# A change to a kernel

A Trainium2 kernel in raw Bass. Each change is traced through the code before it is run; then its result is given, and at the end why.

## The inputs

The reference program's inputs, by name, type and shape:

~~~text
x: float32 [2, 2048, 512]
ctx_2048: float32 [2, 77, 1024]
mask_BxS2_ik0: int32 [2, 77]
L0_attn_Wq: float32 [512, 512]
L0_attn_Wkv_short: float32 [512, 1024]
L0_attn_Wkv_long: float32 [512, 1024]
L0_attn_Wo: float32 [512, 512]
L0_attn_mix_weight: float32 []
L0_attn_decay_factor: float32 []
L0_xattn_b: float32 [1]
L0_ffn_w_gate: float32 [1408, 512]
L0_ffn_w_up: float32 [1408, 512]
L0_ffn_w_down: float32 [512, 1408]
~~~

## The kernel

This version passes the check below. Parts that the changes do not touch are left out, as marked.

~~~python
from contextlib import ExitStack
import concourse.bass as bass
from concourse import mybir
F32 = mybir.dt.float32
F16 = mybir.dt.float16
I32 = mybir.dt.int32
U32 = mybir.dt.uint32
ALU = mybir.AluOpType
ACT = mybir.ActivationFunctionType
AX = mybir.AxisListType
P = 128
B, L, H = 2, 2048, 512
NH, HD = 16, 32
KT = H // P
BANK = 512
EPS = 1e-5
class Rises:
    def __init__(self, sem, per_pass, step=1, credit=0):
        self.sem, self.per_pass, self.step, self.credit = sem, per_pass, step, credit
    def at(self, n, k):
        return n * (self.per_pass * self.step) + (self.credit * self.per_pass + k) * self.step
    def before(self, n, k):
        return self.at(n, k) - self.per_pass * self.step
def wait_apart(eng, rises, value, passed):
    eng.wait_ge(rises.sem, value)
    eng.sem_inc(passed, 1)
# ... lines 27 to 30 left out
FF = 1408
FT = FF // P
FP4 = 16
ROUNDER = 1.5 * 2.0 ** 22
EXPONENT = 0x7F800000
SHADE = 1.0 - 2.0 ** -24
# ... lines 37 to 39 left out
class Quantiser:
    steps = 9
    def __init__(self, nc, dve, links, scratch):
        self.nc, self.dve, self.links, self.scratch, self.k = nc, dve, links, scratch, 0
    def start_pass(self, links_before=0):
        self.k = links_before
    def __call__(self, n, src, dst, width, done):
        nc, dve, sig = self.nc, self.dve, self.links
        blocks = width // FP4
# ... lines 49 to 52 left out
        def link(ins):
            ins.then_inc(sig.sem, 1)
            self.k += 1
            dve.wait_ge(sig.sem, sig.at(n, self.k))
# ... lines 57 to 60 left out
        link(nc.vector.tensor_scalar(m.bitcast(U32), t.bitcast(U32), EXPONENT, None, ALU.bitwise_and))
        link(nc.vector.tensor_scalar(m, m, 1.0, ROUNDER, ALU.max, ALU.mult))
        link(nc.vector.tensor_tensor(t, t, m, ALU.add))
        link(nc.vector.tensor_tensor(t, t, m, ALU.subtract))
        last = nc.vector.tensor_tensor(by16(dst), by16(t), wide(scale), ALU.mult)
        last.then_inc(done.sem, 1)
def prepare(nc, mix_weight, decay_factor, gates, kinkA, kinkB, pos_scr, first_loads):
    with ExitStack() as ctx:
        sb = lambda name, shape, dt: ctx.enter_context(nc.sbuf_tensor(name, shape, dt))
        sem = lambda name: ctx.enter_context(nc.semaphore(name))
        dist_i = sb("dist_int", [P, 2, P], I32)
        dist = sb("dist", [P, 2, P], F32)
        pos_i = sb("pos_int", [P, L // P], I32)
        pos = sb("pos", [P, 2, L // P], F32)
        pos16 = sb("pos_parts", [P, 8, L // P], F16)
        gate_in, gate_exp, counted = sem("c_gate_in"), sem("c_gate_exp"), sem("c_counted")
        linked, parts_done, stored = sem("c_linked"), sem("c_parts_done"), sem("c_stored")
        block = ctx.enter_context(nc.Block())
        @block.sync
        def _(sp):
            sp.dma_start(gates[:, 0:1], mix_weight.to_broadcast([P, 1])).then_inc(gate_in, 16)
            sp.dma_start(gates[:, 1:2], decay_factor.to_broadcast([P, 1])).then_inc(gate_in, 16)
            for dst, src, done in first_loads:
                sp.dma_start(dst, src).then_inc(done, 16)
            sp.wait_ge(parts_done, 1)
            sp.dma_start(pos_scr.rearrange("r (p i) -> p r i", p=P), pos16[:, :, :]).then_inc(stored, 16)
            sp.wait_ge(stored, 16)
        @block.gpsimd
        def _(pool):
            nc.gpsimd.iota(dist_i[:, 0, :], pattern=[[1, P]], base=0, channel_multiplier=-1).then_inc(counted, 1)
            nc.gpsimd.iota(dist_i[:, 1, :], pattern=[[-1, P]], base=0, channel_multiplier=1).then_inc(counted, 1)
            nc.gpsimd.iota(pos_i[:, :], pattern=[[1, L // P]], base=0, channel_multiplier=L // P).then_inc(counted, 1)
        @block.scalar
        def _(act):
            act.wait_ge(gate_in, 32)
            nc.scalar.activation(gates[:, 2:3], gates[:, 0:1], ACT.Exp, scale=-1.0).then_inc(gate_exp, 1)
        @block.vector
        def _(dve):
            done = [0]
            def link(ins):
                ins.then_inc(linked, 1)
                done[0] += 1
                dve.wait_ge(linked, done[0])
            dve.wait_ge(gate_exp, 1)
            link(nc.vector.tensor_scalar_add(gates[:, 2:3], gates[:, 2:3], 1.0))
            link(nc.vector.reciprocal(gates[:, 3:4], gates[:, 2:3]))
            link(nc.vector.tensor_scalar(gates[:, 4:5], gates[:, 3:4], -1.0, 1.0, ALU.mult, ALU.add))
            link(nc.vector.tensor_scalar(gates[:, 5:6], gates[:, 1:2], -1.0, 1.0, ALU.mult, ALU.add))
            link(nc.vector.tensor_scalar(gates[:, 6:7], gates[:, 5:6], -2.0, None, ALU.mult))
            dve.wait_ge(counted, 3)
            link(nc.vector.tensor_copy(dist[:, :, :], dist_i[:, :, :]))
            link(nc.vector.tensor_scalar(dist[:, :, :], dist[:, :, :], 0.0, gates[:, 6:7], ALU.max, ALU.mult))
            link(nc.vector.tensor_copy(kinkA[:, :], dist[:, 0, :]))
            link(nc.vector.tensor_copy(kinkB[:, 0, :], dist[:, 1, :]))
            link(nc.vector.tensor_tensor(kinkB[:, 1, :], dist[:, 1, :], kinkB[:, 0, :], ALU.subtract))
            link(nc.vector.tensor_copy(pos[:, 0, :], pos_i[:, :]))
            link(nc.vector.tensor_scalar(pos[:, 0, :], pos[:, 0, :], gates[:, 5:6], None, ALU.mult))
            link(nc.vector.tensor_copy(pos16[:, 0, :], pos[:, 0, :]))
            link(nc.vector.tensor_tensor(pos[:, 1, :], pos[:, 0, :], pos16[:, 0, :], ALU.subtract))
            link(nc.vector.tensor_copy(pos16[:, 1, :], pos[:, 1, :]))
            link(nc.vector.tensor_tensor(pos16[:, 2, :], pos[:, 1, :], pos16[:, 1, :], ALU.subtract))
            link(nc.vector.tensor_scalar(pos16[:, 3:6, :], pos16[:, 0:3, :], -1.0, None, ALU.mult))
            link(nc.vector.memset(pos16[:, 6, :], 1.0))
            nc.vector.memset(pos16[:, 7, :], -1.0).then_inc(parts_done, 1)
GROUP = 512
NG = L // GROUP
TG = GROUP // P
QKT = 3 * H // P
VT = 2 * TG
JOBS = 3
EXTRA = FT - B * NG
DOWN_TILES = (6, FT - 6)
JOB_WIDE = max(H, max(DOWN_TILES) * P)
JOB_AT = ((0, 3, 6, 9, 12, 14), (0, 3, 7, 12, 14, 16), (0, 3, 7))
JOB_TURNED = ((4, 7, 10, 13, 16, 18), (5, 8, 11, 15, 17, 19), (5, 8, 11))
MEASURE, NORM = 5, 9
UPSCALE = 64.0
PRODUCTS = ((0, 0), (0, 1), (1, 0))
def group_of(x, n):
    return x[bass.ds(n, 1), :, :].rearrange("o (t p) d -> p (o t) d", p=P)
def project(nc, x, w, weights, xg, x_in, qk_scr, v_scr, w_gate, w_up, w_down, wgu, wd_scr):
    with ExitStack() as ctx:
        sb = lambda name, shape, dt: ctx.enter_context(nc.sbuf_tensor(name, shape, dt))
        ps = lambda name, shape, dt: ctx.enter_context(nc.psum_tensor(name, shape, dt))
        sem = lambda name: ctx.enter_context(nc.semaphore(name))
        xT = sb("xn_T_parts", [P, 2, KT, 2, GROUP], F16)
        w_parts = sb("w_qkv_parts", [P, 2, KT, 5 * H], F16)
        parts = sb("qk_parts", [P, 4, 2, GROUP], F16)
# ... lines 149 to 158 left out
        rstd = sb("rstd_p", [P, TG], F32)
        eps = sb("eps_p", [P, 1], F32)
        tp = ps("transposed_p", [P, 2, BANK], F32)
        mm = ps("products_p", [P, 4, BANK], F32)
        wt = ps("w_turned_p", [P, 2 * BANK], F32)
        consts = sem("p_consts")
        ident0 = sem("p_ident0")
        passed = sem("p_passed")
        loaded = [Rises(s, 1, 16) for s in x_in]
        stat = Rises(sem("p_stat"), TG)
        aggr = Rises(sem("p_aggr"), TG)
        rooted = Rises(sem("p_rooted"), 1)
        inverted = Rises(sem("p_inverted"), 1)
# ... lines 172 to 177 left out
        product = Rises(sem("p_product"), QKT + VT, credit=1)
        hi_done = Rises(sem("p_hi"), QKT)
        lo_done = Rises(sem("p_lo"), QKT)
        vs_done = Rises(sem("p_vs"), TG, credit=1)
        vl_done = Rises(sem("p_vl"), TG, credit=1)
        stored = [Rises(sem(f"p_stored{i}"), QKT // 4, 16, credit=1) for i in range(4)]
        v_stored = [Rises(sem(f"p_v_stored{i}"), 1, 16, credit=1) for i in range(2)]
        raw_in = [Rises(sem(f"w_loaded{i}"), 1, 16) for i in range(3)]
        links = Rises(sem("w_linked"), JOBS * (Quantiser.steps - 1))
        quantised = Rises(sem("w_quantised"), JOBS)
        w_turned = Rises(sem("w_turned"), JOBS, credit=1)
        w_copied = Rises(sem("w_copied"), JOBS)
        w_copied_lo = Rises(sem("w_copied_lo"), JOBS)
# ... lines 191 to 197 left out
        def jobs(n, u, left):
# ... lines 199 to 202 left out
            return tiles
        def turned_to(kind, row, width, part):
            if kind == 2:
                return down_T[:, part, 0:width // P, :]
            return f16_parts(wgu[:, :, :, :])[:, 0:KT, kind, part, bass.ds(row * P, P)]
        def over_groups(eng, group):
            with nc.Fori(0, B * NG // 2 - 1, engines=[eng.engine], hint_back_edge=True) as m:
                for u in range(2):
                    group(m * 2 + u, u, 2)
            for u in range(2):
                group(B * NG - 2 + u, u, 1 - u)
        def bank_free(eng, n, j):
            k = j - 4
            if k < 0:
                t, a = divmod(k + VT, 2)
                s = (vs_done, vl_done)[a]
                eng.wait_ge(s.sem, s.before(n, t + 1))
            elif k < QKT:
                eng.wait_ge(lo_done.sem, lo_done.at(n, k + 1))
            else:
                t, a = divmod(k - QKT, 2)
                s = (vs_done, vl_done)[a]
                eng.wait_ge(s.sem, s.at(n, t + 1))
        @block.sync
        def _(sp):
            def load_job(n, u, left, k):
                _, row, src, first, width = jobs(n, u, left)[k]
                if k >= 3 or not isinstance(n, int) or n > 0:
                    sp.wait_ge(quantised.sem, quantised.at(n, count_before(n) + k - 2))
                sp.dma_start(raw[:, k % 3, 0:width], src[bass.ds(row * P, P), first * P:first * P + width])\
                    .then_inc(raw_in[k % 3].sem, 16)
            def after_product(n, u, left, m):
                for k in range(len(jobs(n, u, left))):
                    if m == min(JOB_AT[left][k] + 2, QKT + VT - 1):
                        if k + 3 < len(jobs(n, u, left)):
                            load_job(n, u, left, k + 3)
                        elif left:
                            load_job(n + 1, 1 - u, 2, k % 3)
                    if k == 2 and m == JOB_TURNED[left][k] + 2:
                        sp.wait_ge(w_copied_lo.sem, w_copied_lo.at(n, count_before(n) + 3))
                        first, count = u * DOWN_TILES[0], DOWN_TILES[u]
                        for part in range(2):
                            sp.dma_start(f16_parts(wd_scr)[:, first:first + count, part, bass.ds(n // 2 * P, P)],
                                         down_T[:, part, 0:count, :]).then_inc(down_stored.sem, 16)
            for k in range(3):
                load_job(0, 0, 2, k)
            def group(n, u, left):
                if left > 1:
                    sp.wait_ge(turned.sem, turned.at(n, KT))
                    sp.dma_start(xg[:, u, :, :], group_of(x, n + 2)).then_inc(loaded[u].sem, 16)
                for m in range(QKT):
                    sp.wait_ge(lo_done.sem, lo_done.at(n, m + 1))
                    sp.dma_start(qk_scr[m // KT, bass.ds(n // NG, 1), (m % KT) * P:(m % KT + 1) * P, :,
                                        bass.ds(n % NG, 1), :].rearrange("o p two u n -> (o p) (two u) n"),
                                 parts[:, m % 4, :, :]).then_inc(stored[m % 4].sem, 16)
                    after_product(n, u, left, m)
                for m in range(QKT, QKT + VT):
                    after_product(n, u, left, m)
                for a, done in ((0, vs_done), (1, vl_done)):
                    sp.wait_ge(done.sem, done.at(n, TG))
                    dst = v_scr[a, bass.ds(n // NG * NH, NH), :, bass.ds(n % NG * TG, TG), :]
                    sp.dma_start(dst.rearrange("h p k d -> p h (k d)"),
                                 v_heads[:, a, :, :, :].rearrange("p h k d -> p h (k d)")).then_inc(v_stored[a].sem, 16)
            over_groups(sp, group)
            for s in stored + v_stored:
                sp.wait_ge(s.sem, s.at(B * NG - 1, s.per_pass))
            sp.wait_ge(down_stored.sem, down_stored.at(B * NG - 1, 2))
        @block.gpsimd
        def _(pool):
            give_credit(pool, [copied, copied_lo, product, vs_done, vl_done, w_turned, down_stored] + stored + v_stored)
            nc.gpsimd.memset(ident[:, :], 0.0).then_inc(ident0, 1)
            pool.wait_ge(ident0, 1)
            nc.gpsimd.affine_select(out=ident[:, :], in_=ident[:, :], compare_op=ALU.not_equal, fill=1.0, base=0,
                                    pattern=[[-1, P]], channel_multiplier=1).then_inc(consts, 1)
            nc.gpsimd.memset(eps[:, :], EPS).then_inc(consts, 1)
        @block.vector
        def _(dve):
# ... lines 280 to 454 left out
KB = L // P
NQ = L // BANK
CHUNKS = KB * NQ
UNITS = 4
PASSES = B * NH // 2
PBUF = 8
TURN = 7
PARTS3 = 3 * HD
NPOS = 6
MROW = PARTS3 + NPOS
ASTEPS = 10
TURN_MAX = 10
INVERT = 6
WEIGH = 10
MIX = 11
BY_DMA = (0, 3, 6, 9, 12, 15)
BY_POOL = tuple(b for b in range(KB) if b not in BY_DMA)
ADDS = len(BY_POOL) - 1
POURS = len(BY_DMA)
COUNT_ADDED = KB + 4
COUNT_POURED = KB + 5
def adds_until(kb):
    return max(1, BY_POOL.index(kb))
def chunks_of(i):
    k = (i - ASTEPS) % KB * NQ
    return (1 if i < ASTEPS else 2), list(range(k, k + NQ))
EARLY = (KB - ASTEPS) * NQ
ROW_LOADS = UNITS + 6 * UNITS // 2
def attend(nc, qk_scr, v_scr, gates, kinkA, kinkB, pos_scr, attn_scr):
    with ExitStack() as ctx:
        sb = lambda name, shape, dt: ctx.enter_context(nc.sbuf_tensor(name, shape, dt))
        ps = lambda name, shape, dt: ctx.enter_context(nc.psum_tensor(name, shape, dt))
        sem = lambda name: ctx.enter_context(nc.semaphore(name))
        q_op = [sb(f"q_operand{w}", [P, L], F16) for w in range(UNITS)]
        q_up = [sb(f"q_operand_above{w}", [P, L], F16) if w % 2 == 0 else None for w in range(UNITS)]
        k_op = [sb(f"k_operand{w}", [P, L], F16) for w in range(UNITS)]
        v_op = sb("v_operand", [P, UNITS, KB, HD], F32)
        ones = sb("ones", [P, HD], F32)
        probs = sb("probs_T", [P, PBUF, L], F32)
        added_sum = sb("probs_added", [P, 2, L], F32)
        poured_sum = sb("probs_poured", [P, 2, L], F32)
# ... lines 496 to 504 left out
        pb = ps("scores_kq", [P, 2, BANK], F32)
        po = ps("outputs_T", [P, BANK], F32)
        pc = ps("sums", [P, BANK], F32)
        pt = ps("turned", [P, BANK], F32)
        consts = sem("a_consts")
        chain = sem("a_const_chain")
        rows = sem("a_rows")
        passed = sem("a_passed")
        opened = [Rises(sem(f"a_opened{w}"), 10 - 3 * (w % 2), 16) for w in range(UNITS)]
        maxrow = [Rises(sem(f"a_maxrow{w}"), 2 - w % 2, 16) for w in range(UNITS)]
        scoredA = Rises(sem("a_scored_qk"), UNITS * CHUNKS)
        maxed = Rises(sem("a_maxed"), UNITS * (CHUNKS + 1), credit=1)
        turned = Rises(sem("a_max_turned"), UNITS)
        roundm = Rises(sem("a_max_rounded"), UNITS)
        scoredB = Rises(sem("a_scored_kq"), UNITS * CHUNKS)
        expd = Rises(sem("a_exp"), UNITS * CHUNKS, credit=1)
        summed = Rises(sem("a_pv"), UNITS * KB, credit=1)
        added = Rises(sem("a_added"), UNITS * ADDS, credit=1)
        poured = [Rises(sem(f"a_poured{i}"), UNITS // 2 * POURS, 16) for i in range(2)]
        counted = Rises(sem("a_counted"), UNITS, credit=1)
        counted_poured = Rises(sem("a_counted_poured"), UNITS, credit=1)
# ... lines 526 to 529 left out
        stored = [Rises(sem(f"a_stored{p}"), NQ, 16, credit=1) for p in range(2)]
        block = ctx.enter_context(nc.Block())
        def after(w, n, last, steps=1):
            return (w + steps, n) if w + steps < UNITS else None if last else (w + steps - UNITS, n + 1)
        def unit_before(w, n, first):
            return (w - 1, n) if w > 0 else None if first else (UNITS - 1, n - 1)
        @block.sync
        def _(sp):
            def load(w, n):
                p, a = divmod(w, 2)
                head = n * 2 + p
                def scr(which, part):
                    return qk_scr[which, bass.ds(head // NH, 1), bass.ds(head % NH * HD, HD), part, :, :]\
                        .rearrange("o d u n -> (o d) (u n)")
                s = opened[w].sem
                for dst in (q_op[w], q_up[w]) if a == 0 else (q_op[w],):
                    for r, part in enumerate((0, 0, 1)):
                        sp.dma_start(dst[r * HD:(r + 1) * HD, :], scr(0, part)).then_inc(s, 16)
                for r, part in enumerate((0, 1, 0)):
                    sp.dma_start(k_op[w][r * HD:(r + 1) * HD, :], scr(1 + a, part)).then_inc(s, 16)
                if not isinstance(n, int) or n > 0:
                    sp.wait_ge(summed.sem, summed.before(n, (w + 1) * KB))
                sp.dma_start(v_op[:, w, :, :], v_scr[a, bass.ds(head, 1), :, :, :].rearrange("o p k d -> p (o k) d"))\
                    .then_inc(s, 16)
            def place_max(w, n):
                sp.wait_ge(roundm.sem, roundm.at(n, w + 1))
                for dst in (q_op[w], q_up[w]) if w % 2 == 0 else (q_op[w],):
                    sp.dma_start(dst[MROW:MROW + 1, :], maxT[:, w % 2, :]).then_inc(maxrow[w].sem, 16)
            def store(p, n):
                sp.wait_ge(mixed.sem, mixed.at(n, p + 1))
                for qt in range(NQ):
                    dst = attn_scr[bass.ds(n * 2 + p, 1), :, qt * BANK:(qt + 1) * BANK]
                    sp.dma_start(dst.rearrange("o d q -> (o d) q"), o_mix[qt * HD:(qt + 1) * HD, p, :])\
                        .then_inc(stored[p].sem, 16)
            load(0, 0)
            for w in (0, 2):
                one, minus_one = (pos_scr[r:r + 1, :].to_broadcast([3, L]) for r in (6, 7))
                for dst, src in ((k_op[w], (one, pos_scr[0:3, :], pos_scr[6:7, :])), (q_op[w], (pos_scr[3:6, :], one)),
                                 (q_up[w], (pos_scr[0:3, :], minus_one))):
                    for third, part in enumerate(src):
                        row = PARTS3 + 3 * third
                        sp.dma_start(dst[row:min(row + 3, MROW + third // 2), :], part).then_inc(rows, 16)
            sp.wait_ge(consts, 4)
            for w in (1, 3):
                sp.dma_start(k_op[w][MROW:MROW + 1, :], pos_scr[6:7, :]).then_inc(rows, 16)
            for w in range(1, UNITS):
                load(w, 0)
            sp.wait_ge(rows, 16 * ROW_LOADS)
            place_max(0, 0)
            def one_pass(n, first, last):
                for w in range(UNITS):
                    if after(w, n, last):
                        place_max(*after(w, n, last))
                    if w == 0 and not first:
                        store(1, n - 1)
                    if w == 2:
                        store(0, n)
                    if not last:
                        sp.wait_ge(scoredB.sem, scoredB.at(n, (w + 1) * CHUNKS))
                        load(w, n + 1)
# ... lines 590 to 595 left out
            for s in stored:
                sp.wait_ge(s.sem, s.at(PASSES - 1, s.per_pass))
        @block.gpsimd
        def _(pool):
            give_credit(pool, [maxed, expd, summed, added, counted, taken, weighed, counted_poured] + stored)
            nc.gpsimd.memset(ones[:, :], 1.0).then_inc(consts, 1)
            nc.gpsimd.memset(ident[:, :], 0.0).then_inc(chain, 1)
            pool.wait_ge(chain, 1)
            nc.gpsimd.affine_select(out=ident[:, :], in_=ident[:, :], compare_op=ALU.not_equal, fill=1.0, base=0,
                                    pattern=[[-1, P]], channel_multiplier=1).then_inc(chain, 1)
            pool.wait_ge(chain, 2)
            nc.gpsimd.tensor_copy(ident16[:, :], ident[:, :]).then_inc(consts, 1)
            def add(w, n, b):
                total = added_sum[:, w % 2, :]
                wait_apart(pool, expd, expd.at(n, (w * KB + b + 1) * NQ), passed)
                if b == BY_POOL[1]:
                    first = probs[:, BY_POOL[0], :]
                    wait_apart(pool, counted, counted.at(n, w - 1), passed)
                else:
                    first = total
                    wait_apart(pool, added, added.at(n, w * ADDS + adds_until(b) - 1), passed)
                nc.gpsimd.tensor_tensor(total, first, probs[:, b % PBUF, :], ALU.add).then_inc(added.sem, 1)
            def pour(w, n, b):
                i = BY_DMA.index(b)
                total, landed = poured_sum[:, w % 2, :], poured[w % 2]
                wait_apart(pool, expd, expd.at(n, (w * KB + b + 1) * NQ), passed)
                if i == 0:
                    wait_apart(pool, counted_poured, counted_poured.at(n, w - 1), passed)
                    nc.gpsimd.dma_start(total, probs[:, b % PBUF, :]).then_inc(landed.sem, 16)
                else:
                    wait_apart(pool, landed, landed.at(n, w // 2 * POURS + i), passed)
                    nc.gpsimd.dma_start(total, probs[:, b % PBUF, :], accum_op=ALU.add).then_inc(landed.sem, 16)
            def one_pass(n, first, last):
                for w in range(UNITS):
                    for b in range(KB):
                        if b in BY_DMA:
                            pour(w, n, b)
                        elif b != BY_POOL[0]:
                            add(w, n, b)
            one_pass(0, True, False)
            with nc.Fori(0, (PASSES - 2) // TURN, engines=[pool.engine], hint_back_edge=True) as m:
                for i in range(TURN):
                    one_pass(m * TURN + (i + 1), False, False)
            one_pass(PASSES - 1, False, True)
        @block.scalar
        def _(act):
            def round_max(w, n):
                act.wait_ge(turned.sem, turned.at(n, w + 1))
                if w >= 2:
                    act.wait_ge(maxrow[w - 2].sem, maxrow[w - 2].at(n, maxrow[w - 2].per_pass))
                elif not isinstance(n, int) or n > 0:
                    s = maxrow[w + 2]
                    act.wait_ge(s.sem, s.before(n, s.per_pass))
                nc.scalar.copy(maxT[:, w % 2, :], pt[0:KB, 0:P]).then_inc(roundm.sem, 1)
            round_max(0, 0)
            def one_pass(n, first, last):
                for w in range(UNITS):
                    for kb in range(KB):
                        if kb == (TURN_MAX + 2) % KB and after(w, n, last):
                            round_max(*after(w, n, last))
                        u, b = divmod(w * KB + kb - PBUF, KB)
                        act.wait_ge(summed.sem, summed.at(n, u * KB + b + 1))
                        if b in BY_POOL:
                            act.wait_ge(added.sem, added.at(n, u * ADDS + adds_until(b)))
                        elif u >= 0 or not first:
                            landed = poured[u % 2]
                            act.wait_ge(landed.sem, landed.at(n, u // 2 * POURS + BY_DMA.index(b) + 1))
                        for qt in range(NQ):
                            k = (w * KB + kb) * NQ + qt
                            act.wait_ge(scoredB.sem, scoredB.at(n, k + 1))
                            nc.scalar.activation(probs[:, kb % PBUF, qt * BANK:(qt + 1) * BANK], pb[:, k % 2, :], ACT.Exp)\
                                .then_inc(expd.sem, 1)
            one_pass(0, True, False)
            with nc.Fori(0, (PASSES - 2) // TURN, engines=[act.engine], hint_back_edge=True) as m:
                for i in range(TURN):
                    one_pass(m * TURN + (i + 1), False, False)
            one_pass(PASSES - 1, False, True)
        @block.vector
        def _(dve):
            for w in (1, 3):
                nc.vector.memset(q_op[w][PARTS3:P, :], 0.0)
                nc.vector.memset(k_op[w][PARTS3:P, :], 0.0).then_inc(consts, 1)
            def max_chunk(w, n, c):
                k = w * CHUNKS + c
                dve.wait_ge(scoredA.sem, scoredA.at(n, k + 1))
                nc.vector.reduce_max(rowmax[:, w % 2, c // NQ, c % NQ:c % NQ + 1], pa[:, k % 3, :], AX.X)\
                    .then_inc(maxed.sem, 1)
            def negate(w, n):
# ... lines 684 to 694 left out
            def invert(w, n, r):
                dve.wait_ge(counted_poured.sem, counted_poured.at(n, w + 1))
                nc.vector.reciprocal(pc[:, r * P:(r + 1) * P], pc[:, r * P:(r + 1) * P]).then_inc(inverted.sem, 1)
            def weigh(w, n):
                dve.wait_ge(taken.sem, taken.at(n, w + 1))
                dve.wait_ge(inverted.sem, inverted.at(n, (w + 1) * NQ))
                if w == 2:
                    dve.wait_ge(mixed.sem, mixed.at(n, 1))
# ... lines 703 to 707 left out
            def mix(p, n):
                dve.wait_ge(weighed.sem, weighed.at(n, 2 * p + 2))
                dve.wait_ge(stored[p].sem, stored[p].before(n, NQ))
                nc.vector.tensor_tensor(o_mix[:, p, :], o_w[:, :], pc[:, :], ALU.add).then_inc(mixed.sem, 1)
            def one_pass(n, first, last):
                for w in range(UNITS):
                    ahead, back = after(w, n, last), unit_before(w, n, first)
                    for i in range(KB):
                        if i == KB - 1:
                            take(w, n)
                        if back and INVERT <= i < INVERT + NQ:
                            invert(*back, i - INVERT)
                        if back and i == WEIGH:
                            weigh(*back)
                        distance, chunks = chunks_of(i)
                        unit = after(w, n, last, distance)
                        for c in chunks if unit else ():
                            max_chunk(*unit, c)
                            if c == CHUNKS - 1:
                                negate(*unit)
                        if back and i == MIX and back[0] % 2:
                            mix(back[0] // 2, back[1])
# ... lines 730 to 734 left out
            for r in range(NQ):
                invert(UNITS - 1, PASSES - 1, r)
            weigh(UNITS - 1, PASSES - 1)
            mix(1, PASSES - 1)
        @block.tensor
        def _(pe):
            pe.wait_ge(consts, 4)
            pe.wait_ge(rows, 16 * ROW_LOADS)
            def score(out, lhsT, rhs, start, stop):
                return nc.tensor.matmul(out, lhsT, rhs, start=start, stop=stop, skip_group_check=True)
            def runs(tile, chunk):
                r = tile - chunk * NQ
                if r < 0:
                    return [(0, NQ, 1)]
                if r >= NQ:
                    return [(0, NQ, -1)]
                return [x for x in ((0, r, -1), (r, 1, 0), (r + 1, NQ - 1 - r, 1)) if x[1]]
            def scores_for_max(w, n, c):
                t, kc = divmod(c, NQ)
                k = w * CHUNKS + c
                if c == 0:
                    pe.wait_ge(opened[w].sem, opened[w].at(n, opened[w].per_pass))
                if k >= 3:
                    pe.wait_ge(maxed.sem, maxed.at(n, k - 2 + (k - 3) // CHUNKS))
                else:
                    m = max(j for j in range(UNITS * CHUNKS) if j % 3 == k)
                    pe.wait_ge(maxed.sem, maxed.before(n, m + 1 + m // CHUNKS))
                bank = pa[:, k % 3, :]
                if w % 2:
                    last = score(bank, q_op[w][0:PARTS3, t * P:(t + 1) * P],
                                 k_op[w][0:PARTS3, kc * BANK:(kc + 1) * BANK], True, True)
                else:
                    for i, (r, m, side) in enumerate(runs(t, kc)):
                        q = (q_up if side > 0 else q_op)[w]
                        out = bank[:, r * P:(r + m) * P]
                        last = score(out, q[0:MROW, t * P:(t + 1) * P],
                                     k_op[w][0:MROW, kc * BANK + r * P:kc * BANK + (r + m) * P], i == 0, side != 0)
                        if side == 0:
                            last = score(out, ident16[:, :], kinkA[:, :], False, True)
                last.then_inc(scoredA.sem, 1)
            def turn_max(w, n):
                pe.wait_ge(maxed.sem, maxed.at(n, (w + 1) * (CHUNKS + 1)))
                if w > 0 or not isinstance(n, int) or n > 0:
                    pe.wait_ge(roundm.sem, roundm.at(n, w))
                nc.tensor.transpose(pt[0:KB, 0:P], negmax[:, w % 2, :], ident[:, :]).then_inc(turned.sem, 1)
            def scores_for_exp(w, n, kb, qt):
                if kb == 0 and qt == 0:
                    pe.wait_ge(maxrow[w].sem, maxrow[w].at(n, maxrow[w].per_pass))
                number = (w * KB + kb) * NQ + qt
                pe.wait_ge(expd.sem, expd.at(n, number - 1))
                k = k_op[w][0:MROW + 1, kb * P:(kb + 1) * P]
                bank = pb[:, number % 2, :]
# ... lines 787 to 796 left out
                last.then_inc(scoredB.sem, 1)
            def times_v(w, n, kb):
                if kb == 0:
                    pe.wait_ge(taken.sem, taken.at(n, w))
                pe.wait_ge(expd.sem, expd.at(n, (w * KB + kb + 1) * NQ))
                for qt in range(NQ):
                    last = nc.tensor.matmul(po[qt * HD:(qt + 1) * HD, :], v_op[:, w, kb, :],
                                            probs[:, kb % PBUF, qt * BANK:(qt + 1) * BANK], start=kb == 0, stop=kb == KB - 1)
                last.then_inc(summed.sem, 1)
            def count(src, done, first, last):
                for qt in range(NQ):
                    mm = nc.tensor.matmul(pc[qt * HD:(qt + 1) * HD, :], ones[:, :], src[:, qt * BANK:(qt + 1) * BANK],
                                          start=first, stop=last)
                mm.then_inc(done.sem, 1)
            def count_added(w, n):
                if w % 2:
                    pe.wait_ge(weighed.sem, weighed.at(n, w))
                elif w == 2:
                    pe.wait_ge(mixed.sem, mixed.at(n, 1))
                elif not isinstance(n, int) or n > 0:
                    pe.wait_ge(mixed.sem, mixed.before(n, 2))
                pe.wait_ge(added.sem, added.at(n, (w + 1) * ADDS))
                count(added_sum[:, w % 2, :], counted, True, False)
            def count_poured(w, n):
                landed = poured[w % 2]
                pe.wait_ge(landed.sem, landed.at(n, (w // 2 + 1) * POURS))
                count(poured_sum[:, w % 2, :], counted_poured, False, True)
            def counts(w, n, i):
                if i == COUNT_ADDED:
                    count_added(w, n)
                if i == COUNT_POURED:
                    count_poured(w, n)
            for c in range(CHUNKS):
                scores_for_max(0, 0, c)
            turn_max(0, 0)
            for c in range(EARLY):
                scores_for_max(1, 0, c)
                if NQ <= c < NQ + 6:
                    scores_for_exp(0, 0, *divmod(c - NQ, NQ))
            def one_pass(n, first, last):
                for w in range(UNITS):
                    ahead, back = after(w, n, last), unit_before(w, n, first)
                    def scores(kb, qt):
                        if kb < KB:
                            scores_for_exp(w, n, kb, qt)
                        elif ahead:
                            scores_for_exp(*ahead, kb - KB, qt)
                    for i in range(KB):
                        distance, chunks = chunks_of(i)
                        unit = after(w, n, last, distance)
                        def maxima(c):
                            if unit:
                                scores_for_max(*unit, chunks[c])
                        times_v(w, n, i)
                        counts(w, n, i)
                        if back:
                            counts(*back, KB + i)
                        scores(i + 1, 2)
                        maxima(0)
                        scores(i + 1, 3)
                        maxima(1)
                        if ahead and i == TURN_MAX:
                            turn_max(*ahead)
                        maxima(2)
                        scores(i + 2, 0)
                        maxima(3)
                        scores(i + 2, 1)
            one_pass(0, True, False)
            with nc.Fori(0, (PASSES - 2) // TURN, engines=[pe.engine], hint_back_edge=True) as m:
                for i in range(TURN):
                    one_pass(m * TURN + (i + 1), False, False)
            one_pass(PASSES - 1, False, True)
            end = (UNITS - 1, PASSES - 1)
            for i in range(KB):
                counts(*end, KB + i)
CTX, CD = 77, 1024
XH, XD = 8, 64
PAIR = 2 * CTX
FW = 2 * P
PIECES = [(k * FW, min(FW, FF - k * FW)) for k in range(-(-FF // FW))]
HALVES = ((0, 3 * FW), (3 * FW, FF - 3 * FW))
HB = ((0, 4), (4, 4), (8, 3))
NT = B * L // P
MASKED = -1e30
ORDER_PE = (
# ... lines 882 to 885 left out
ORDER_DVE = (
# ... lines 887 to 890 left out
ORDER_ACT = (
# ... lines 892 to 896 left out
ORDER_POOL = (
    ("add cross", 0), ("low h1", -2), ("divide x", 0), ("round x", 0), ("low x", 0), ("low h0", -1),
)
DOWN_ORDER = [int(kind[-1]) for kind, _ in ORDER_PE if kind[:4] == "down"]
class Turns:
    def __init__(self, sem, order, kind):
        self.sem, self.values = sem, {}
        for i in range(-3, NT + 3):
            for name, ahead in order:
                if name.startswith(kind) and 0 <= i + ahead < NT:
                    self.values[int(name[-1]), i + ahead] = len(self.values) + 1
    def passed(self, eng, k, n):
        if n >= 0:
            eng.wait_ge(self.sem, self.values[k, n])
class Mark:
    def __init__(self, sem, per_tile=1, step=1):
        self.sem, self.per_tile, self.step = sem, per_tile, step
    def passed(self, eng, n, k=None):
# ... lines 915 to 921 left out
def finish(nc, x, attn_scr, wo, ctx_in, mask, bias, wgu, wd_scr, out):
    with ExitStack() as ctx:
        sb = lambda name, shape, dt: ctx.enter_context(nc.sbuf_tensor(name, shape, dt))
        ps = lambda name, shape, dt: ctx.enter_context(nc.psum_tensor(name, shape, dt))
        sem = lambda name: ctx.enter_context(nc.semaphore(name))
# ... lines 927 to 978 left out
        M = lambda name, per=1, step=1: Mark(sem("f_" + name), per, step)
# ... lines 980 to 995 left out
        T = lambda name, order, kind: Turns(sem("f_" + name), order, kind)
# ... lines 997 to 1004 left out
        def _(sp):
            sp.dma_start(wo_sb[:, :, :], wo.rearrange("(c p) n -> p c n", p=P)).then_inc(weights, 16)
            sp.dma_start(ctx_sb[:, :, :], ctx_in.rearrange("b s d -> s b d")).then_inc(weights, 16)
            sp.dma_start(mask_i[:, :, :].rearrange("p b s -> p (b s)"),
                         mask.rearrange("(o b) s -> o (b s)", o=1).to_broadcast([P, B * CTX])).then_inc(weights, 16)
            sp.dma_start(bias_f[:, :], bias.rearrange("(o b) -> o b", o=1).to_broadcast([P, 1])).then_inc(weights, 16)
            def load(n):
                t = n % 2
                summed1.passed(sp, n - 2)
                sp.dma_start(aT[:, t, :, :], attn_scr[n // KB, :, n % KB * P:(n % KB + 1) * P]
                             .rearrange("(c p) q -> p c q", p=P)).then_inc(got[t].sem, 16)
                sp.dma_start(xt[:, t, :], x[n, :, :]).then_inc(got[t].sem, 16)
            def send(n):
                summed3.passed(sp, n)
                sp.dma_start(out[n, :, :], yo[:, n % 2, :]).then_inc(sent[n % 2].sem, 16)
            load(0)
            load(1)
            sp.dma_start(wd[:, :, :, :], f16_parts(wd_scr)).then_inc(wd_in, 16)
            for i in range(-2, NT + 2):
                if 2 <= i + 4 < NT:
                    load(i + 4)
                if 0 <= i - 2 < NT:
                    send(i - 2)
            for i in range(2):
                sent[i].passed(sp, NT // 2 - 1)
# ... lines 1030 to 1151 left out
            def link(ins, k):
                ins.then_inc(mask_link, 1)
                dve.wait_ge(mask_link, k)
# ... lines 1155 to 1344 left out
def kernel(**inputs):
# ... lines 1346 to 1350 left out
    for name, a in inputs.items():
# ... lines 1352 to 1355 left out
        aps[name] = nc.dram_tensor(name, a.shape, mybir.dt.from_np(a.dtype), kind="ExternalInput").ap()
    out = nc.dram_tensor("out", (B * L // P, P, H), F32, kind="ExternalOutput").ap()
    qk_scr = nc.dram_tensor("qk_parts_dram", (3, B, H, 2, NG, GROUP), F16, kind="Internal").ap()
    pos_scr = nc.dram_tensor("positions_dram", (8, L), F16, kind="Internal").ap()
    attn_scr = nc.dram_tensor("attention_dram", (B, H, L), F32, kind="Internal").ap()
    x = aps["x"]
    v_scr = nc.dram_tensor("v_dram", (2, B * NH, P, KB, HD), F32, kind="Internal").ap()
    x_groups = x.rearrange("b (g t) d -> (b g) t d", t=GROUP)
    wkv_s, wkv_l = aps["L0_attn_Wkv_short"], aps["L0_attn_Wkv_long"]
    wd_scr = nc.dram_tensor("w_down_dram", (P, FT, H), F32, kind="Internal").ap()
    with (nc.sbuf_tensor("w_gate_up", [P, KT, 2, FF], F32) as wgu, nc.sbuf_tensor("gates", [P, 8], F32) as gates,
          nc.sbuf_tensor("kink_qk", [P, P], F16) as kinkA, nc.sbuf_tensor("kink_kq", [P, 2, P], F16) as kinkB):
        with ExitStack() as ctx:
            w = ctx.enter_context(nc.sbuf_tensor("w_qkv", [P, KT, 5 * H], F32))
            xg = ctx.enter_context(nc.sbuf_tensor("x_groups", [P, 2, TG, H], F32))
            weights = [ctx.enter_context(nc.semaphore(f"p_weights{i}")) for i in range(5)]
            x_in = [ctx.enter_context(nc.semaphore(f"p_loaded{u}")) for u in range(2)]
# ... lines 1373 to 1386 left out
~~~

## The check

Each version is built for the chip and then run in the instruction-level simulator with its race detector on. The run must end, and the outputs must be finite and agree with the reference within bounds. A version can fail by a data race, a semaphore race, a deadlock, NaN or inf, wrong values, a read of memory that it has not written, or a refusal by the build. The simulator fills memory that was never written with NaN and refuses most reads of bytes that still belong to an earlier tile. The race detector takes semaphore waits and drains, with what follows from them, as order. Queue order serves between TensorE's matmuls and transposes, except in the row-tile case below; on another engine it does not order a compute instruction's write after an earlier compute instruction's read, whatever the distance. It also counts as data races, when nothing orders them, two engines on one PSUM bank and 32-partition quadrant, reads included; two matmuls from different row tiles of one tiling mode into one bank and quadrant; and two Pool instructions in which different Q7 cores both read or both write the same 16 partitions, the cores being counted from each operand's start partition. A wait on an engine's compute instruction covers its earlier compute instructions. Most reads of SBUF or PSUM bytes last written under another tensor's name are refused, padding included.

## Change 1, to the kernel above

~~~diff
--- before.py
+++ after.py
@@ -64,7 +64,11 @@
         link(nc.vector.tensor_tensor(t, t, m, ALU.subtract))
         last = nc.vector.tensor_tensor(by16(dst), by16(t), wide(scale), ALU.mult)
         last.then_inc(done.sem, 1)
+PENDING = {}
 def prepare(nc, mix_weight, decay_factor, gates, kinkA, kinkB, pos_scr, first_loads):
+    kept = ExitStack()
+    pos16 = kept.enter_context(nc.sbuf_tensor("pos_parts", [P, 8, L // P], F16))
+    PENDING["positions"] = kept, pos16, pos_scr
     with ExitStack() as ctx:
         sb = lambda name, shape, dt: ctx.enter_context(nc.sbuf_tensor(name, shape, dt))
         sem = lambda name: ctx.enter_context(nc.semaphore(name))
@@ -72,9 +76,8 @@
         dist = sb("dist", [P, 2, P], F32)
         pos_i = sb("pos_int", [P, L // P], I32)
         pos = sb("pos", [P, 2, L // P], F32)
-        pos16 = sb("pos_parts", [P, 8, L // P], F16)
         gate_in, gate_exp, counted = sem("c_gate_in"), sem("c_gate_exp"), sem("c_counted")
-        linked, parts_done, stored = sem("c_linked"), sem("c_parts_done"), sem("c_stored")
+        linked = sem("c_linked")
         block = ctx.enter_context(nc.Block())
         @block.sync
         def _(sp):
@@ -82,9 +85,6 @@
             sp.dma_start(gates[:, 1:2], decay_factor.to_broadcast([P, 1])).then_inc(gate_in, 16)
             for dst, src, done in first_loads:
                 sp.dma_start(dst, src).then_inc(done, 16)
-            sp.wait_ge(parts_done, 1)
-            sp.dma_start(pos_scr.rearrange("r (p i) -> p r i", p=P), pos16[:, :, :]).then_inc(stored, 16)
-            sp.wait_ge(stored, 16)
         @block.gpsimd
         def _(pool):
             nc.gpsimd.iota(dist_i[:, 0, :], pattern=[[1, P]], base=0, channel_multiplier=-1).then_inc(counted, 1)
@@ -121,7 +121,7 @@
             link(nc.vector.tensor_tensor(pos16[:, 2, :], pos[:, 1, :], pos16[:, 1, :], ALU.subtract))
             link(nc.vector.tensor_scalar(pos16[:, 3:6, :], pos16[:, 0:3, :], -1.0, None, ALU.mult))
             link(nc.vector.memset(pos16[:, 6, :], 1.0))
-            nc.vector.memset(pos16[:, 7, :], -1.0).then_inc(parts_done, 1)
+            link(nc.vector.memset(pos16[:, 7, :], -1.0))
 GROUP = 512
 NG = L // GROUP
 TG = GROUP // P
@@ -139,7 +139,8 @@
 def group_of(x, n):
     return x[bass.ds(n, 1), :, :].rearrange("o (t p) d -> p (o t) d", p=P)
 def project(nc, x, w, weights, xg, x_in, qk_scr, v_scr, w_gate, w_up, w_down, wgu, wd_scr):
-    with ExitStack() as ctx:
+    kept, pos16, pos_scr = PENDING["positions"]
+    with kept, ExitStack() as ctx:
         sb = lambda name, shape, dt: ctx.enter_context(nc.sbuf_tensor(name, shape, dt))
         ps = lambda name, shape, dt: ctx.enter_context(nc.psum_tensor(name, shape, dt))
         sem = lambda name: ctx.enter_context(nc.semaphore(name))
@@ -162,6 +163,7 @@
         mm = ps("products_p", [P, 4, BANK], F32)
         wt = ps("w_turned_p", [P, 2 * BANK], F32)
         consts = sem("p_consts")
+        pos_stored = sem("p_positions_stored")
         ident0 = sem("p_ident0")
         passed = sem("p_passed")
         loaded = [Rises(s, 1, 16) for s in x_in]
@@ -181,7 +183,8 @@
         vs_done = Rises(sem("p_vs"), TG, credit=1)
         vl_done = Rises(sem("p_vl"), TG, credit=1)
         stored = [Rises(sem(f"p_stored{i}"), QKT // 4, 16, credit=1) for i in range(4)]
-        v_stored = [Rises(sem(f"p_v_stored{i}"), 1, 16, credit=1) for i in range(2)]
+        v_stored = [Rises(nc.alloc_semaphore(f"p_v_stored{i}"), 1, 16, credit=1) for i in range(2)]
+        PENDING["v stored"] = v_stored
         raw_in = [Rises(sem(f"w_loaded{i}"), 1, 16) for i in range(3)]
         links = Rises(sem("w_linked"), JOBS * (Quantiser.steps - 1))
         quantised = Rises(sem("w_quantised"), JOBS)
@@ -246,6 +249,7 @@
                                          down_T[:, part, 0:count, :]).then_inc(down_stored.sem, 16)
             for k in range(3):
                 load_job(0, 0, 2, k)
+            sp.dma_start(pos_scr.rearrange("r (p i) -> p r i", p=P), pos16[:, :, :]).then_inc(pos_stored, 16)
             def group(n, u, left):
                 if left > 1:
                     sp.wait_ge(turned.sem, turned.at(n, KT))
@@ -264,7 +268,8 @@
                     sp.dma_start(dst.rearrange("h p k d -> p h (k d)"),
                                  v_heads[:, a, :, :, :].rearrange("p h k d -> p h (k d)")).then_inc(v_stored[a].sem, 16)
             over_groups(sp, group)
-            for s in stored + v_stored:
+            sp.wait_ge(pos_stored, 16)
+            for s in stored:
                 sp.wait_ge(s.sem, s.at(B * NG - 1, s.per_pass))
             sp.wait_ge(down_stored.sem, down_stored.at(B * NG - 1, 2))
         @block.gpsimd
@@ -464,22 +469,23 @@
 MROW = PARTS3 + NPOS
 ASTEPS = 10
 TURN_MAX = 10
-INVERT = 6
-WEIGH = 10
-MIX = 11
+INVERT = 7
+WEIGH = 11
+MIX = 12
 BY_DMA = (0, 3, 6, 9, 12, 15)
 BY_POOL = tuple(b for b in range(KB) if b not in BY_DMA)
 ADDS = len(BY_POOL) - 1
 POURS = len(BY_DMA)
 COUNT_ADDED = KB + 4
-COUNT_POURED = KB + 5
+COUNT_POURED = KB + 6
+POOL_ORDER = (0, 2, 4, 3, 5, 7, 6, 8, 10, 9, 11, 13, 12, 14, 15)
+DIRECT = range(12, KB)
 def adds_until(kb):
     return max(1, BY_POOL.index(kb))
 def chunks_of(i):
     k = (i - ASTEPS) % KB * NQ
     return (1 if i < ASTEPS else 2), list(range(k, k + NQ))
 EARLY = (KB - ASTEPS) * NQ
-ROW_LOADS = UNITS + 6 * UNITS // 2
 def attend(nc, qk_scr, v_scr, gates, kinkA, kinkB, pos_scr, attn_scr):
     with ExitStack() as ctx:
         sb = lambda name, shape, dt: ctx.enter_context(nc.sbuf_tensor(name, shape, dt))
@@ -508,7 +514,9 @@
         pt = ps("turned", [P, BANK], F32)
         consts = sem("a_consts")
         chain = sem("a_const_chain")
-        rows = sem("a_rows")
+        rows = [sem(f"a_rows{i}") for i in range(2)]
+        zeroed = sem("a_zeroed")
+        v_written = PENDING["v stored"]
         passed = sem("a_passed")
         opened = [Rises(sem(f"a_opened{w}"), 10 - 3 * (w % 2), 16) for w in range(UNITS)]
         maxrow = [Rises(sem(f"a_maxrow{w}"), 2 - w % 2, 16) for w in range(UNITS)]
@@ -533,6 +541,16 @@
             return (w + steps, n) if w + steps < UNITS else None if last else (w + steps - UNITS, n + 1)
         def unit_before(w, n, first):
             return (w - 1, n) if w > 0 else None if first else (UNITS - 1, n - 1)
+        def load_positions(eng, w):
+            one, minus_one = (pos_scr[r:r + 1, :].to_broadcast([3, L]) for r in (6, 7))
+            for dst, src in ((k_op[w], (one, pos_scr[0:3, :], pos_scr[6:7, :])), (q_op[w], (pos_scr[3:6, :], one)),
+                             (q_up[w], (pos_scr[0:3, :], minus_one))):
+                for third, part in enumerate(src):
+                    row = PARTS3 + 3 * third
+                    eng.dma_start(dst[row:min(row + 3, MROW + third // 2), :], part).then_inc(rows[w // 2], 16)
+        def v_was_written(eng):
+            for s in v_written:
+                eng.wait_ge(s.sem, s.at(B * NG - 1, 1))
         @block.sync
         def _(sp):
             def load(w, n):
@@ -549,6 +567,8 @@
                     sp.dma_start(k_op[w][r * HD:(r + 1) * HD, :], scr(1 + a, part)).then_inc(s, 16)
                 if not isinstance(n, int) or n > 0:
                     sp.wait_ge(summed.sem, summed.before(n, (w + 1) * KB))
+                if w == 0 and isinstance(n, int) and n == 0:
+                    v_was_written(sp)
                 sp.dma_start(v_op[:, w, :, :], v_scr[a, bass.ds(head, 1), :, :, :].rearrange("o p k d -> p (o k) d"))\
                     .then_inc(s, 16)
             def place_max(w, n):
@@ -562,19 +582,13 @@
                     sp.dma_start(dst.rearrange("o d q -> (o d) q"), o_mix[qt * HD:(qt + 1) * HD, p, :])\
                         .then_inc(stored[p].sem, 16)
             load(0, 0)
-            for w in (0, 2):
-                one, minus_one = (pos_scr[r:r + 1, :].to_broadcast([3, L]) for r in (6, 7))
-                for dst, src in ((k_op[w], (one, pos_scr[0:3, :], pos_scr[6:7, :])), (q_op[w], (pos_scr[3:6, :], one)),
-                                 (q_up[w], (pos_scr[0:3, :], minus_one))):
-                    for third, part in enumerate(src):
-                        row = PARTS3 + 3 * third
-                        sp.dma_start(dst[row:min(row + 3, MROW + third // 2), :], part).then_inc(rows, 16)
-            sp.wait_ge(consts, 4)
+            load_positions(sp, 2)
+            sp.wait_ge(zeroed, 4)
             for w in (1, 3):
-                sp.dma_start(k_op[w][MROW:MROW + 1, :], pos_scr[6:7, :]).then_inc(rows, 16)
+                sp.dma_start(k_op[w][MROW:MROW + 1, :], pos_scr[6:7, :]).then_inc(rows[1], 16)
             for w in range(1, UNITS):
                 load(w, 0)
-            sp.wait_ge(rows, 16 * ROW_LOADS)
+            sp.wait_ge(rows[1], 16 * (7 + 2))
             place_max(0, 0)
             def one_pass(n, first, last):
                 for w in range(UNITS):
@@ -605,6 +619,11 @@
                                     pattern=[[-1, P]], channel_multiplier=1).then_inc(chain, 1)
             pool.wait_ge(chain, 2)
             nc.gpsimd.tensor_copy(ident16[:, :], ident[:, :]).then_inc(consts, 1)
+            pool.wait_ge(consts, 2)
+            for i, operand in enumerate((q_op[1], k_op[1], q_op[3], k_op[3])):
+                nc.gpsimd.memset(operand[PARTS3:P, :], 0.0).then_inc(zeroed, 1)
+                pool.wait_ge(zeroed, i + 1)
+            v_was_written(pool)
             def add(w, n, b):
                 total = added_sum[:, w % 2, :]
                 wait_apart(pool, expd, expd.at(n, (w * KB + b + 1) * NQ), passed)
@@ -627,10 +646,12 @@
                     nc.gpsimd.dma_start(total, probs[:, b % PBUF, :], accum_op=ALU.add).then_inc(landed.sem, 16)
             def one_pass(n, first, last):
                 for w in range(UNITS):
-                    for b in range(KB):
+                    for b in POOL_ORDER:
+                        if last and w == UNITS - 1 and b in DIRECT:
+                            continue
                         if b in BY_DMA:
                             pour(w, n, b)
-                        elif b != BY_POOL[0]:
+                        else:
                             add(w, n, b)
             one_pass(0, True, False)
             with nc.Fori(0, (PASSES - 2) // TURN, engines=[pool.engine], hint_back_edge=True) as m:
@@ -672,9 +693,6 @@
             one_pass(PASSES - 1, False, True)
         @block.vector
         def _(dve):
-            for w in (1, 3):
-                nc.vector.memset(q_op[w][PARTS3:P, :], 0.0)
-                nc.vector.memset(k_op[w][PARTS3:P, :], 0.0).then_inc(consts, 1)
             def max_chunk(w, n, c):
                 k = w * CHUNKS + c
                 dve.wait_ge(scoredA.sem, scoredA.at(n, k + 1))
@@ -738,8 +756,8 @@
             mix(1, PASSES - 1)
         @block.tensor
         def _(pe):
-            pe.wait_ge(consts, 4)
-            pe.wait_ge(rows, 16 * ROW_LOADS)
+            pe.wait_ge(consts, 2)
+            pe.wait_ge(rows[0], 16 * 7)
             def score(out, lhsT, rhs, start, stop):
                 return nc.tensor.matmul(out, lhsT, rhs, start=start, stop=stop, skip_group_check=True)
             def runs(tile, chunk):
@@ -803,24 +821,36 @@
                     last = nc.tensor.matmul(po[qt * HD:(qt + 1) * HD, :], v_op[:, w, kb, :],
                                             probs[:, kb % PBUF, qt * BANK:(qt + 1) * BANK], start=kb == 0, stop=kb == KB - 1)
                 last.then_inc(summed.sem, 1)
-            def count(src, done, first, last):
+            def count(src, first, last):
                 for qt in range(NQ):
                     mm = nc.tensor.matmul(pc[qt * HD:(qt + 1) * HD, :], ones[:, :], src[:, qt * BANK:(qt + 1) * BANK],
                                           start=first, stop=last)
-                mm.then_inc(done.sem, 1)
-            def count_added(w, n):
+                return mm
+            def sums_free(w, n):
                 if w % 2:
                     pe.wait_ge(weighed.sem, weighed.at(n, w))
                 elif w == 2:
                     pe.wait_ge(mixed.sem, mixed.at(n, 1))
                 elif not isinstance(n, int) or n > 0:
                     pe.wait_ge(mixed.sem, mixed.before(n, 2))
+            def count_added(w, n):
+                sums_free(w, n)
                 pe.wait_ge(added.sem, added.at(n, (w + 1) * ADDS))
-                count(added_sum[:, w % 2, :], counted, True, False)
+                count(added_sum[:, w % 2, :], True, False).then_inc(counted.sem, 1)
             def count_poured(w, n):
                 landed = poured[w % 2]
                 pe.wait_ge(landed.sem, landed.at(n, (w // 2 + 1) * POURS))
-                count(poured_sum[:, w % 2, :], counted_poured, False, True)
+                count(poured_sum[:, w % 2, :], False, True).then_inc(counted_poured.sem, 1)
+            def count_last(w, n):
+                sums_free(w, n)
+                for kb in DIRECT:
+                    pe.wait_ge(expd.sem, expd.at(n, (w * KB + kb + 1) * NQ))
+                    count(probs[:, kb % PBUF, :], kb == DIRECT[0], False)
+                landed = poured[w % 2]
+                pe.wait_ge(added.sem, added.at(n, (w + 1) * ADDS - sum(b in BY_POOL for b in DIRECT)))
+                count(added_sum[:, w % 2, :], False, False)
+                pe.wait_ge(landed.sem, landed.at(n, (w // 2 + 1) * POURS - sum(b in BY_DMA for b in DIRECT)))
+                count(poured_sum[:, w % 2, :], False, True).then_inc(counted_poured.sem, 1)
             def counts(w, n, i):
                 if i == COUNT_ADDED:
                     count_added(w, n)
@@ -829,6 +859,7 @@
             for c in range(CHUNKS):
                 scores_for_max(0, 0, c)
             turn_max(0, 0)
+            pe.wait_ge(rows[1], 16 * (7 + 2))
             for c in range(EARLY):
                 scores_for_max(1, 0, c)
                 if NQ <= c < NQ + 6:
@@ -866,9 +897,7 @@
                 for i in range(TURN):
                     one_pass(m * TURN + (i + 1), False, False)
             one_pass(PASSES - 1, False, True)
-            end = (UNITS - 1, PASSES - 1)
-            for i in range(KB):
-                counts(*end, KB + i)
+            count_last(UNITS - 1, PASSES - 1)
 CTX, CD = 77, 1024
 XH, XD = 8, 64
 PAIR = 2 * CTX
~~~

### Trace

1. The hunks, in order.
- `prepare`: `pos16` moves to a kept stack stored in `PENDING`. The semaphores `parts_done` and `stored` and the store to `pos_scr` go. The last memset gets `link`.
- `project`: it enters `kept`, adds `pos_stored`, issues the `pos_scr` store and waits for it at the end. `v_stored` comes from `nc.alloc_semaphore`, and its end wait goes.
- Constants: INVERT/WEIGH/MIX become 7/11/12 and COUNT_POURED becomes KB+6. POOL_ORDER and DIRECT are new, and ROW_LOADS goes.
- `attend` setup: `rows` becomes two semaphores, and `zeroed`, `v_written`, `load_positions` and `v_was_written` are new.
- `attend` sync: a wait for v, new position loads, and waits on `zeroed` and `rows[1]`.
- `attend` gpsimd: four memsets on the odd operands, a wait for v, a new order, and DIRECT skipped in the last unit.
- `attend` vector: its memsets go.
- `attend` tensor: waits on `consts` 2, `rows[0]` and `rows[1]`; `count` returns the matmul; `sums_free` and `count_last` are new.

2. `pos16` in `prepare` and `project`. The DVE writes end with `link(nc.vector.memset(pos16[:, 7, :], -1.0))`, whose wait on `linked` precedes the end of the block. The sync read, `sp.dma_start(pos_scr.rearrange(...), pos16[:, :, :])`, comes in `project`'s block, under the same tensor. Is the scratch in memory before `attend` reads it? `sp.wait_ge(pos_stored, 16)` waits for its one DMA. The Trainium skill's DMA page says that the full 16 means all data landed. The tile is 8·16·2 = 256 bytes. `kept` is listed before the inner stack in `with kept, ExitStack()`, so it closes after it.

3. `v_stored` crossing phases. `s.at(B * NG - 1, 1)` is at(7, 1) = 7·16 + (1+1)·16 = 144, which is the credit plus eight stores. It is the value that the removed end wait used, since per_pass is 1. In `attend`, `load(0, 0)` reaches `v_was_written(sp)` before the `v_op` load. Later `load` calls follow on the same queue, after that wait, so `v_scr` reads are ordered.

4. Could the `v_heads` bytes be overwritten while the stores still read them? Printed `project` tensors below its declaration sum to 40960 (w) + 16384 (xg) + 256 + 16384 (xT) + 40960 + 8192 = 123136 bytes, if `w` and `xg` come first. On the `attend` side, operands take 40960, `v_op` 8192, `ones` 128 and `probs` 65536, which is 114816, and `added_sum` starts there. So the operand loads and `ones` lie below `v_heads`. `added_sum` is written after the pool's `v_was_written`. `ident` is declared in left-out lines, as is `v_heads`, so whether the early `nc.gpsimd.memset(ident...)` overlaps cannot be decided here. It stays open.

5. POOL_ORDER. BY_POOL is 1, 2, 4, 5, 7, 8, 10, 11, 13, 14, and the order omits 1 only. Adds come as 2, 4, 5, 7, 8, 10, 11, 13, 14 and pours as 0, 3, 6, 9, 12, 15, both rising, so `adds_until` and `POURS + i` keep their numbers. Does taking 4 before 3 lock a slot? The exponential of kb 4 needs the former unit's block 12, already poured by then. Block 13 before 12 needs exp 13, which needs block 5. Block 3 is needed only by exp 11, and nothing ahead of 3 in the order waits on exp 11.

6. Shifted steps. PE issues `count_poured` at i = 6, ahead of that step's maxima, and DVE's `invert` starts at i = 7. The `maxed` values that PE needs before i = 6 come from DVE steps up to 5. `weigh` at 11 follows the inversions at 7 to 10, and `mix` follows at 12. `take` at 15 stays last. No cycle forms; the interior of `take` and `weigh` is left out.

7. `count_last(3, PASSES-1)`. DIRECT 12 to 15 reads slots 4, 5, 6 and 7 after `expd`. The pool skips adds 13 and 14 and pours 12 and 15. The waits are added 36−2 = 34 and poured 12−2 = 10, equal to what is issued. `start` is true for kb 12 in each of four separate 32-partition outputs, and the later matmuls accumulate. ACT's last waits reach block 7 only. The final `invert` finds `counted_poured` raised, since `count_poured` for unit 3 is replaced by this one increment.

8. The zeroing. Four Pool memsets start at partition 96 with 32 rows, chained through `zeroed`. Sync waits `zeroed` 4 before writing row 102 of `k_op[1]` and `k_op[3]`. `consts` now has two increments, `ones` and `ident16`, and PE waits for 2, which matches.

9. The row loads. `load_positions(eng, w)` issues 3 + 2 + 2 = 7 DMAs, each `.then_inc(rows[w // 2], 16)`. For w = 2 that is `rows[1]`, and the two single-row loads also name `rows[1]`, giving 9·16 = 144. `sp.wait_ge(rows[1], 16 * (7 + 2))` and the PE wait before unit 1 match this.

10. Who raises `rows[0]`? PE begins with `pe.wait_ge(rows[0], 16 * 7)`, that is 112. Only `load_positions` with w = 0 would touch index 0 (w 1 would also give 0, but `q_up[1]` is None). The old loop `for w in (0, 2)` is removed, and its replacement is the single line `load_positions(sp, 2)`. Could a call sit on another engine, as the `eng` parameter suggests? The gpsimd additions are the `consts` wait, the memset loop, `v_was_written(pool)`, the new order and the DIRECT skip. The scalar block is printed whole and unchanged, opening with `round_max(0, 0)`. The vector hunk only removes lines, and the tensor hunks add no DMA. Left-out lines were there before the change and cannot call a function defined by it. Hunk offsets agree too: +20, then +14 after a net loss of 6, then +19 after 5 pool lines, so no hunk is missing.

11. Following it. `rows[0]` stays at 0, so PE never issues `scores_for_max(0, 0, 0)`. `scoredA` stays at 0, so DVE does not pass its first `max_chunk`. `turned` is not raised, so ACT stays in `round_max(0, 0)`. Sync finishes its first loads and then stands in `place_max(0, 0)` on `roundm`. Pool stands on `expd` for block 0. All five engines wait. Had PE gone on, rows 96 to 101 of `k_op[0]`, `q_op[0]` and `q_up[0]` would have been read with no writer, but the wait comes first.

12. Weighing. The missing load for w = 0 is certain on every schedule, and it stops the run at the start of `attend`. The open point of step 4 would be met slightly earlier, but rests on unseen declarations. The forecast is a hang: PE waits for ever for 112 on `rows[0]`, with the other engines behind it.

Verdict before the run: it deadlocks (chance of passing: 3 in 100).

### Result

The version deadlocked.

~~~text
DeadlockException: Deadlock detected!
simulate(): machine quiescent with 18 timeline(s) still parked — deadlock:
  core 0 I-20673: parked on SemWait { wait: SyncWait { sync_type: semaphore, id: 159, ant_name: Some("a_scored_qk"), wait_mode: sem_ge_imm, wait_value: Some(1), wait_reg: None }, receive_overhead_ns: 7 }
  core 0 I-29854: parked on SemWait { wait: SyncWait { sync_type: semaphore, id: 147, ant_name: Some("a_rows0"), wait_mode: sem_ge_imm, wait_value: Some(112), wait_reg: None }, receive_overhead_ns: 12 }
  core 0 I-3573: parked on SemWait { wait: SyncWait { sync_type: semaphore, id: 162, ant_name: Some("a_max_rounded"), wait_mode: sem_ge_imm, wait_value: Some(1), wait_reg: None }, receive_overhead_ns: 0 }
[cut]
~~~

## Trying a fix

Step 10 of the trace found this fault. The line parked on `a_rows0` for 112 is PE's `rows[0]` wait, and `a_scored_qk` and `a_max_rounded` at 1 are its followers. The repair must issue the seven loads for `w = 0`; sync already issues those for `w = 2`.

~~~diff
--- before.py
+++ after.py
@@ -583,5 +583,6 @@
                         .then_inc(stored[p].sem, 16)
             load(0, 0)
-            load_positions(sp, 2)
+            for w in (0, 2):
+                load_positions(sp, w)
             sp.wait_ge(zeroed, 4)
             for w in (1, 3):
~~~

Seven DMAs at 16 raise `rows[0]` to exactly 112, while `rows[1]` still reaches 144. They write rows 96 to 101 of unit 0's operands and row 102 of `k_op[0]`, apart from the rows that `load` and `place_max` write. The new risk is only what the hang hid: the early `ident` memset against `v_heads`, left open in step 4, and the later schedule. The printed waits for the later schedule hold, so a pass is likely. Chance of passing: 85 in 100.

The patched version passed the check.

The pass confirms that the missing loads were the only fault that the check meets, and that step 4's open overlap raises nothing in the simulator; the patched version was not run on a chip. The patch cures the fault. The seven loads now stand on sync behind `v_was_written(sp)`, but PE's first scores wait for `opened[0]`, which counts the `v_op` load anyway. By the printed code, ahead of `round_max(0, 0)` on ACT would be another place.

## Why change 1 failed

The rule, from the code and the message, is that a wait needs increments that reach its value. Before the change the loop `for w in (0, 2)` and one semaphore, waited at `16 * ROW_LOADS`, kept loads and wait together. A chip would hang too: the Trainium skill's page on hangs lists unsatisfiable semaphore waits as a usual cause (not run).

The trace in hindsight. Step 10 decided it, with the right cause, checked against the removed loop, the whole scalar block and the hunk offsets. Step 11 named the chain that followed. Step 5's "Block 3 is needed only by exp 11" is false: `pour` of block 6 also waits for it (`w // 2 * POURS + i` with i = 2 counts blocks 0 and 3), and `count_poured` needs all six. Its conclusion that no slot locks stands, since block 6 comes after block 3 in the order and `count_poured` runs on PE in the next unit. Step 4 and parts of step 6 rested on left-out lines; the patched version keeps those lines and passes the check, which settles them for the simulator only.

To carry over. When one semaphore is split into several or a load loop becomes a helper called per unit, list for each semaphore the calls that raise it and sum their increments against every wait.
